# A change to a kernel

A Trainium2 kernel in raw Bass. Each change is traced through the code before it is run; then its result is given, and at the end why.

## The inputs

From the reference program:

~~~python
kernel_name = 'mk_flamingo_gated_d2_seqx_r4_4f5c08'
~~~

The reference program's inputs, by name, type and shape:

~~~text
x: float32 [8, 100, 256]
ctx_1024: float32 [8, 361, 256]
g_xattn: float32 [2]
g_ffn: float32 [2]
L0_xattn_w_ref: float32 [256, 512]
L0_xattn_b_ref: float32 [512]
L0_xattn_w_attn: float32 [256, 768]
L0_xattn_b_attn: float32 [768]
L0_xattn_w_proj: float32 [256, 256]
L0_xattn_b_proj: float32 [256]
L0_ffn_clip_x: float32 [1]
L0_ffn_clip_down: float32 [1]
L0_ffn_w_gate: float32 [704, 256]
L0_ffn_w_up: float32 [704, 256]
L0_ffn_w_down: float32 [256, 704]
L1_xattn_w_q: float32 [256, 256]
L1_xattn_b_q: float32 [256]
L1_xattn_w_k: float32 [256, 256]
L1_xattn_b_k: float32 [256]
L1_xattn_w_v: float32 [256, 256]
L1_xattn_b_v: float32 [256]
L1_xattn_w_o: float32 [256, 256]
L1_xattn_b_o: float32 [256]
L1_ffn_gate_w: float32 [256, 8]
L1_ffn_gate_b: float32 [8]
L1_ffn_w1: float32 [8, 256, 1024]
L1_ffn_b1: float32 [8, 1024]
L1_ffn_w2: float32 [8, 1024, 256]
L1_ffn_b2: float32 [8, 256]
~~~

## The kernel

This version passes the check below. Parts that the changes do not touch are left out, as marked.

~~~python
from contextlib import ExitStack
import concourse.bass as bass
from concourse import mybir
ALU = mybir.AluOpType
ACT = mybir.ActivationFunctionType
F32 = mybir.dt.float32
F16 = mybir.dt.float16
X = mybir.AxisListType.X
XY = mybir.AxisListType.XY
P = 128
WS = 16.0
MAGIC = 12582912.0
EPS = 1e-5
QMAX = 127.0
BIG = 32768.0
def flamingo(nc, x, ctx_seq, g_xattn, g_ffn,
# ... lines 17 to 20 left out
    B, T, D = x.shape
    TC = ctx_seq.shape[1]
    NT = B * T
    H = 16
    DH = D // H
    KC = D // P
    NTILE = -(-NT // P)
# ... lines 28 to 30 left out
    NI = w_gate.shape[0]
    NIB = -(-NI // P)
    LASTI = NI - (NIB - 1) * P
    E = w1.shape[0]
    DF = w1.shape[2]
    FC = DF // P
    CH = -(-TC // 3)
    CSZ = [CH, (TC - CH) // 2, (TC - CH) // 2]
    COFF = [0, CSZ[0], CSZ[0] + CSZ[1]]
    KROWS = 4 * DH
# ... lines 41 to 45 left out
    GW = HG * VW
# ... lines 47 to 56 left out
    with top:
        def sb(name, shape, dt=F32, es=top):
            return es.enter_context(nc.sbuf_tensor(name, shape, dt))
        def sem(name):
            return top.enter_context(nc.semaphore(name))
        PS = top.enter_context(nc.psum_tensor("PS", [P, 8, 512], F32))
# ... lines 63 to 66 left out
        misc = [PS[:, 5, :], PS[:, 6, :], PS[:, 7, :]]
        xr = sb("xr", [P, NTILE, D])
        xn = sb("xn", [P, NTILE, D])
        xTh = sb("xTh", [P, KC, NT], F16)
        xTl = sb("xTl", [P, KC, NT], F16)
        ident = sb("ident", [P, P])
# ... lines 73 to 79 left out
        tg = sb("tg", [P, 4])
# ... lines 81 to 85 left out
        bpr = sb("bpr", [P, 2, D])
# ... lines 87 to 98 left out
        magic = sb("magic", [P, 2])
# ... lines 100 to 110 left out
        s_dve = sem("vector_step")
# ... lines 112 to 116 left out
        s_wd = sem("wide_product_done")
        s_wh = sem("wide_high_half_done")
        s_wf = sem("wide_tile_freed")
# ... lines 120 to 122 left out
        s_mf = sem("misc_bank_freed")
# ... lines 124 to 135 left out
        s_nm = [sem(f"max_row_loaded{p}") for p in range(2)]
# ... lines 137 to 161 left out
        def pool_rstd(pool, k):
            pool.wait_ge(s_var, k + 1)
            nc.gpsimd.tensor_tensor(rstd[:, :], veps[:, :], mhalf[:, :], ALU.pow).then_inc(s_rstd, 1)
        def transpose_rows(pe, n, kc, k=None):
            for t, (t0, tn) in enumerate(TT):
                if k is not None:
                    pe.wait_ge(s_xn, k * NTILE + t + 1)
                last = nc.tensor.transpose(wide[n % 4][:, t0:t0 + tn], xn[0:tn, t, kc * P:(kc + 1) * P],
                                           ident[0:tn, 0:tn])
            last.then_inc(s_wd, 1)
        def project_T(pe, n, wh, wl, mb):
# ... lines 173 to 177 left out
            last.then_inc(s_wd, 1)
        def wide_hi(act, n, dst, bias=None):
            act.wait_ge(s_wd, n + 1)
            src = wide[n % 4][:, 0:NT]
            if bias is None:
                nc.scalar.activation(dst, src, ACT.Copy).then_inc(s_wh, 1)
            else:
                nc.scalar.activation(dst, src, ACT.Identity, bias=bias).then_inc(s_wh, 1)
        def wide_lo(dve, n, hi, dst, bias=None, nh=None):
            dve.wait_ge(s_wh, (n if nh is None else nh) + 1)
            src = wide[n % 4][:, 0:NT]
            if bias is None:
                nc.vector.tensor_tensor(dst, src, hi, ALU.subtract).then_inc(s_wf, 1)
            else:
# ... lines 192 to 197 stand in the diff
        KSa = sb("KS", [P, 2, H, S0], F16, es_att)
        KS = [KSa[0:KROWS + 1, p] for p in range(2)]
        QS = [sb(f"QS{p}", [KROWS + 1, H, T], F16, es_att) for p in range(2)]
        PT = sb("PT", [P, 4, H, T], F32, es_att)
        qh = sb("qh", [P, KC, NT], F16, es_att)
        ql = sb("ql", [P, KC, NT], F16, es_att)
        aallw = sb("aall", [P, B, D], F32, es_att)
        aall = aallw[0:T]
        mx = [sb(f"mx{p}", [T, H], F32, es_att) for p in range(2)]
        nm = [sb(f"nm{p}", [H, T], F16, es_att) for p in range(2)]
# ... lines 208 to 218 stand in the diff
        Vs = sb("Vs", [T, B, H, VW], F32, es_a)
        wah = sb("wah", [P, KC, 3 * D], F16, es_a)
        wal = sb("wal", [P, KC, 3 * D], F16, es_a)
        wrh = sb("wrh", [P, KC, D], F16, es_a)
        wrl = sb("wrl", [P, KC, D], F16, es_a)
# ... lines 224 to 310 left out
        def pe_PV(pe, j, o, h, layer, stn, mkn, nrn):
# ... lines 312 to 325 left out
            dst = pv_bank[0:GW, g * T:(g + 1) * T]
# ... lines 327 to 346 left out
        def act_hi_K(act, j, o, k, n):
# ... lines 348 to 351 left out
            nc.scalar.activation(kc_[l][p][:, 0, mb, :], misc[MBANK[UK + k]][:, 0:TC], ACT.Identity,
                                 bias=bcol[:, 2 + l, mb:mb + 1]).then_inc(s_mh, 1)
        def act_exp(act, j, o, t, layer, stn):
# ... lines 355 to 358 left out
            if layer == 0:
                kn, bias = (T, 0.0) if c == 0 else (CSZ[c - 1], ctxb[0:CSZ[c - 1], 0:1])
            else:
                kn, bias = CSZ[c], 0.0
# ... lines 363 to 412 left out
        def sp_ctx(sp, j, o):
            p = o % 2
            b = 2 * j + o
            src = ctx_seq[bass.ds(b, 1), :, :].rearrange("a t d -> (a t) d")
# ... lines 417 to 429 left out
        def sp_stack_in(sp, j, o, mb, dst, dram, own):
# ... lines 431 to 433 left out
            if own:
                src = dram[hs, :, :, bass.ds(b * T, T)].rearrange("h d s t -> (d s) h t")
            else:
                src = dram[bass.ds(b, 1), hs].rearrange("b h d s t -> (d s) (b h) t")
# ... lines 438 to 443 left out
        def sp_stack1(sp, j, o, mb, keys=True, queries=True):
# ... lines 445 to 449 left out
        with nc.Block() as block:
            @block.sync
            def _(sp):
# ... lines 453 to 493 left out
                def round0(j, u, ctx, keys, nxt):
# ... lines 495 to 501 left out
                    if ctx:
                        sp.wait_ge(s_mf, n0 + 2)
                        sp_ctx(sp, j, u + 4)
                    if keys:
                        sp.wait_ge(s_mf, n0 + 4)
                        sp_keys_out(sp, j, u + 2, 0)
                        sp.wait_ge(s_mf, n0 + 6)
# ... lines 509 to 511 left out
                    if nxt:
                        sp.wait_ge(s_mf, n1 + 1)
                        sp.dma_start(QS[1 - p][KROWS:KROWS + 1, :, :], nm[1 - p][:, :]).then_inc(s_nm[1 - p], 16)
# ... lines 515 to 517 left out
                    if nxt:
                        sp.wait_ge(s_mf, n1 + 4)
                        sp.dma_start(v1_dram[bass.ds(2 * j + u + 1, 1)].rearrange("b p n -> (b p) n"),
                                     V1s[1 - p][:, :, :, :].rearrange("p c h v -> p (c h v)")).then_inc(s_v1w[1 - p], 16)
                with sp.Fori(0, B // 2 - 2) as j:
                    for u in range(2):
# ... lines 524 to 533 stand in the diff
                nc.gpsimd.memset(xr[:, FULL, :], 0.0).then_inc(s_pad, 1)
                nc.gpsimd.memset(ident[:, :], 0.0)
                nc.gpsimd.memset(krow[:, :], WS * WS)
# ... lines 537 to 542 left out
                nc.gpsimd.memset(magic[:, 1:2], -MAGIC).then_inc(s_const, 1)
                pool.wait_ge(s_const, 1)
                nc.gpsimd.affine_select(out=ident[:, :], in_=ident[:, :], compare_op=ALU.not_equal, fill=1.0,
                                        base=0, pattern=[[-1, P]], channel_multiplier=1).then_inc(s_const, 1)
                nc.gpsimd.affine_select(out=bigid[:, :], in_=bigid[:, :], compare_op=ALU.not_equal, fill=BIG,
                                        base=0, pattern=[[-1, T]], channel_multiplier=1).then_inc(s_const, 1)
                nc.gpsimd.affine_select(out=maskv[:, 0:T], in_=maskv[:, 0:T], compare_op=ALU.is_ge, fill=-BIG,
                                        base=0, pattern=[[-1, T]], channel_multiplier=1).then_inc(s_const, 1)
# ... lines 551 to 558 left out
                def masks(j, u):
                    for g in range(H // HG):
                        hs = slice(g * HG, (g + 1) * HG)
                        pool.wait_ge(s_exp, 16 * (2 * j + u) + 4 * g + 2)
                        pool.sem_inc(s_mb, 1)
                        nc.gpsimd.affine_select(out=PT[0:T, 0, hs, :], in_=PT[0:T, 0, hs, :], compare_op=ALU.is_ge,
                                                fill=0.0, base=0, pattern=[[0, HG], [1, T]], channel_multiplier=-1)
# ... lines 566 to 574 stand in the diff
                        (bcol[:, 0, :], b_attn[0:D].rearrange("(k p) -> p k", p=P)),
                        (bcol[:, 1, :], b_attn[D:2 * D].rearrange("(k p) -> p k", p=P)),
# ... lines 577 to 582 left out
                    act.dma_start(dst, src, allow_slow_non_contiguous=k <= 4).then_inc(s_bias, 16)
                act.wait_ge(s_wr[0], 16)
                nc.scalar.activation(wah[:, :, :], r_attn, ACT.Copy, scale=WS).then_inc(s_wh8, 1)
                for kc in range(KC):
                    wide_hi(act, kc, xTh[:, kc, :])
                for dst, src in (
# ... lines 589 to 594 left out
                    act.dma_start(dst, src).then_inc(s_small, 16)
# ... lines 596 to 605 left out
                nc.scalar.activation(gwh[:, :, :], gwr[:, :, :], ACT.Copy, scale=WS).then_inc(s_wh8, 1)
                nc.scalar.activation(tg[:, :], gts[:, :], ACT.Tanh)
                nc.scalar.activation(clipt[:, :], clips[:, :], ACT.Tanh, scale=0.5).then_inc(s_tanh, 1)
                for n, dsts in ((8, (w1kh[:, 0], wvh[:, :, 1])), (9, (w1kh[:, 1], wph[:, 1]))):
                    act.wait_ge(s_wd, n + 1)
# ... lines 611 to 614 left out
                for o in range(2):
                    for kc in range(KC):
                        act_hi_T(act, 0, o, kc, 6 * o + kc)
                    for k in range(4):
# ... lines 619 to 628 stand in the diff
                                act_hi_T(act, j, u + 2, k, n0 + k)
                            else:
                                act_hi_K(act, j, u + 2, k - 2, n0 + k)
                    act_evac(act, j, u, 0)
                with act.Fori(0, B // 2 - 1) as j:
# ... lines 634 to 640 stand in the diff
                for kc in range(KC):
                    transpose_rows(pe, kc, kc, 0)
# ... lines 643 to 649 left out
                for n in range(2):
# ... lines 651 to 657 left out
                    last.then_inc(s_wd, 1)
                pe.wait_ge(s_wr[2], 64)
                for n in range(2):
                    pe.wait_ge(s_wf, 8 + n - 3)
                    for i in range(2):
                        for kc in range(KC):
                            for ob in range(KC):
                                o0 = 512 * i + kc * D + ob * P
                                last = nc.tensor.transpose(wide[(8 + n) % 4][:, o0:o0 + P],
                                                           r_l1[2 * n + i][:, ob, kc * P:(kc + 1) * P], ident[:, :])
                    last.then_inc(s_wd, 1)
# ... lines 669 to 678 left out
                for h in range(H):
                    pe_SM(pe, 0, 0, h, 0, 0)
# ... lines 681 to 687 stand in the diff
                        if t == 4:
                            pe.wait_ge(s_vsb[u], 16 * (j + 1))
                        pe_ST(pe, j, u, t, 0, 0, 0)
                        if keys and t in TKS:
                            k = TKS[t]
                            if k < 2:
                                pe_T(pe, j, u + 2, k, n0 + k)
                            else:
                                pe_K(pe, j, u + 2, k - 2, n0 + k, n0 + 1)
                        if nxt:
                            for _ in range(SMH[t]):
                                pe_SM(pe, j, u + 1, h, 0, 0)
# ... lines 700 to 705 stand in the diff
                    for i in range(4):
                        pe_PV(pe, j, u, 12 + i, 0, 0, 0, 0)
                        if nxt and i == 0:
                            pe_V(pe, j, u + 1, 0, n1 + 1)
# ... lines 710 to 721 stand in the diff
                layernorm_stats(dve)
                layernorm_rows(dve, 0)
                dve.wait_ge(s_bias, 16 * 8)
                nc.vector.tensor_scalar(brow[:, :, :], brow[:, :, :], WS, None, ALU.mult)
                nc.vector.tensor_scalar(bcol[:, :, :], bcol[:, :, :], WS, None, ALU.mult).then_inc(s_biasp, 1)
                dve.wait_ge(s_wh8, 1)
                nc.vector.scalar_tensor_tensor(out=wal[:, :, :], in0=r_attn, scalar=WS, in1=wah[:, :, :],
                                               op0=ALU.mult, op1=ALU.subtract).then_inc(s_split, 1)
# ... lines 730 to 780 left out
                def round0(j, u, keys, nxt):
                    i = 2 * j + u
                    n0 = 16 + 10 * i
                    nh0 = 12 + 6 * i
                    h = 0
                    for t in range(16):
                        if keys and t in TKS:
                            k = TKS[t]
                            if k == 2 and not (isinstance(j, int) and i < 2):
                                pass
                            if k < 2:
                                dve_lo_T(dve, j, u + 2, k, n0 + k, nh0 + k)
                            else:
                                dve_lo_K(dve, j, u + 2, k - 2, n0 + k, nh0 + k)
                        if nxt:
                            for _ in range(SMH[t]):
                                dve_max(dve, j, u + 1, h, 0, 0)
                                h += 1
                        if nxt and t == NSTEP:
                            n1 = n0 + (UN if keys else 0)
                            dve_N(dve, j, u + 1, n1)
                    if nxt:
                        for c in range(3):
                            dve_V(dve, j, u + 1, c, n1 + 1 + c)
                    dve_norm(dve, j, u, 0)
                with dve.Fori(0, B // 2 - 1) as j:
# ... lines 807 to 814 stand in the diff
        U = {name: 10 + k for k, name in enumerate(PLAN)}
        HALVES = ["a0", "a1", "q_x0", "q_x1", "q0", "q1", "o_a0", "o_a1", "m_x0", "m_x1"]
        UH = {name: 8 + k for k, name in enumerate(HALVES)}
        def W(name):
            return wide[U[name] % 4]
        def pe_free(pe, name):
            pe.wait_ge(s_wf, U[name] - 3)
        def pe_attT(pe, kc, name):
            pe_free(pe, name)
            for b in range(B):
                o0 = 512 * (b // 4) + (b % 4) * T
                last = nc.tensor.transpose(W(name)[:, o0:o0 + T], aall[:, b, kc * P:(kc + 1) * P], ident[0:T, 0:T])
            last.then_inc(s_wd, 1)
        def act_attT(act, kc, name):
            act.wait_ge(s_wd, U[name] + 1)
            src = W(name).rearrange("p (a n) -> p a n", a=2)[:, :, 0:4 * T]
            nc.scalar.activation(aTh[:, kc, :].rearrange("p (a n) -> p a n", a=2), src, ACT.Copy).then_inc(s_wh, 1)
        def dve_attT(dve, kc, name):
            dve.wait_ge(s_wh, UH[name] + 1)
            src = W(name).rearrange("p (a n) -> p a n", a=2)[:, :, 0:4 * T]
            nc.vector.tensor_tensor(aTl[:, kc, :].rearrange("p (a n) -> p a n", a=2), src,
                                    aTh[:, kc, :].rearrange("p (a n) -> p a n", a=2), ALU.subtract).then_inc(s_wf, 1)
        def pe_out_proj(pe, l, names):
            for t, (t0, tn) in enumerate(TT):
                if t % 4 == 0:
                    pe_free(pe, names[t // 4])
                o0 = (t % 4) * D
                for kc in range(KC):
                    last = split3(pe, W(names[t // 4])[0:tn, o0:o0 + D], aTh[:, kc, t0:t0 + tn],
                                  aTl[:, kc, t0:t0 + tn], wph[:, l, kc, :], wpl[:, l, kc, :], kc == 0, kc == KC - 1)
                if t % 4 == 3 or t == FULL:
# ... lines 846 to 859 stand in the diff
                o0 = (t0 % 4) * D
                ins = nc.vector.scalar_tensor_tensor(
                    out=xr[0:rows, t0:t1, :], in0=W(name)[0:rows, o0:o0 + (t1 - t0) * D].rearrange(
                        "p (t d) -> p t d", d=D), scalar=scalar[0:rows, :], in1=xr[0:rows, t0:t1, :],
                    op0=ALU.mult, op1=ALU.add)
# ... lines 865 to 867 left out
                else:
                    ins.then_inc(s_dve, 1)
                    step[0] += 1
                    dve.wait_ge(s_dve, step[0])
        def pe_max_bcast(pe, nm_, nb_, k):
            pe.wait_ge(s_am, k)
            pe_free(pe, nm_)
            nc.tensor.transpose(W(nm_)[0:1, 0:P], small[:, 2:3], ident[:, :]).then_inc(s_wd, 1)
            pe.wait_ge(s_wf, U[nm_] + 1)
            nc.tensor.matmul(W(nb_)[:, 0:1], ones[0:1, :], row1[:, :], start=True, stop=True).then_inc(s_wd, 1)
        def dve_max_bcast(dve, nm_, nb_, clip, col):
            dve.wait_ge(s_wd, U[nm_] + 1)
            nc.vector.tensor_reduce(row1[:, :], W(nm_)[0:1, 0:P], X, ALU.max).then_inc(s_wf, 1)
            dve.wait_ge(s_wd, U[nb_] + 1)
            nc.vector.tensor_scalar(small[:, col:col + 1], W(nb_)[:, 0:1], clip, None, ALU.mult).then_inc(s_wf, 1)
            dve.wait_ge(s_wf, U[nb_] + 1)
            nc.vector.reciprocal(small[:, col + 1:col + 2], small[:, col:col + 1]).then_inc(s_dve, 1)
            step[0] += 1
# ... lines 886 to 899 stand in the diff
        hid = PTf[:, 0:3, :].rearrange("p c n -> p (c n)")[:, 0:NIB * NT].rearrange("p (i n) -> p i n", i=NIB)
# ... lines 901 to 909 stand in the diff
        s_hq = sem("hidden_rounded")
# ... lines 911 to 939 stand in the diff
                    act.wait_ge(s_wd, U[f"gate{ib}"] + 1)
                    if ib >= 2:
                        act.wait_ge(s_wf, U[f"up{ib - 2}"] + 1)
                    nc.scalar.activation(th[ib % 2][0:n, :], W(f"gate{ib}")[0:n, 0:NT], ACT.Tanh,
                                         scale=fac[0:n, 0, ib:ib + 1]).then_inc(s_th, 1)
                for ib in range(NIB):
                    n = P if ib < NIB - 1 else LASTI
                    act.wait_ge(s_hq, ib + 1)
                    nc.scalar.activation(hq[0:n, ib, :], hid[0:n, ib, :], ACT.Identity, bias=magic[0:n, 1:2]
                                         ).then_inc(s_hz, 1)
            @block.tensor
            def _(pe):
                for kc in range(KC):
# ... lines 953 to 978 stand in the diff
                                            start=True, stop=True)
                last.then_inc(s_wd, 1)
                pe_max_bcast(pe, "xm", "xb", 1)
# ... lines 982 to 985 left out
                pe.wait_ge(s_wf, U["x1"] + 1)
                for ib in range(NIB):
                    n = P if ib < NIB - 1 else LASTI
                    for m, wt in (("gate", wgT), ("up", wuT)):
# ... lines 990 to 995 left out
                        last.then_inc(s_wd, 1)
                pe_max_bcast(pe, "hm", "hb", 2)
                pe_free(pe, "y1")
                for ib in range(NIB):
                    n = P if ib < NIB - 1 else LASTI
                    pe.wait_ge(s_hz, ib + 1)
                    for t, (t0, tn) in enumerate(TT):
# ... lines 1003 to 1006 left out
                        if ib == NIB - 1 and t in (3, FULL):
                            last.then_inc(s_wd, 1)
            @block.vector
            def _(dve):
                def link(ins):
                    ins.then_inc(s_dve, 1)
# ... lines 1013 to 1031 stand in the diff
                layernorm_stats(dve)
                layernorm_rows(dve, 1)
# ... lines 1034 to 1051 stand in the diff
                link(nc.vector.tensor_scalar(xn[:, :, :], xn[:, :, :], small[:, 5:6], MAGIC, ALU.mult, ALU.add))
                nc.vector.tensor_scalar(xn[:, :, :], xn[:, :, :], MAGIC + QMAX, MAGIC - QMAX - 1.0, ALU.min, ALU.max
                                        ).then_inc(s_xq, 1)
                link(nc.vector.tensor_scalar(fac[:, 0, :], wm[:, 0:NIB], small[:, 4:5], 0.5, ALU.mult, ALU.mult))
                nc.vector.tensor_scalar(fac[:, 1, :], wm[:, NIB:2 * NIB], small[:, 4:5], None, ALU.mult).then_inc(s_sc, 1)
                dve.wait_ge(s_sc, 1)
                link(nc.vector.tensor_tensor(fac[:, 2, :], fac[:, 0, :], fac[:, 1, :], ALU.mult))
                for kc in range(KC):
                    dve.wait_ge(s_wd, U[f"x{kc}"] + 1)
                    nc.vector.tensor_scalar(xTh[:, kc, :], W(f"x{kc}")[:, 0:NT], -MAGIC, None, ALU.add).then_inc(s_wf, 1)
                link(nc.vector.memset(hmx[:, :], 0.0))
                for ib in range(NIB):
# ... lines 1064 to 1069 left out
                    dve.wait_ge(s_wd, U[f"up{ib}"] + 1)
                    nc.vector.scalar_tensor_tensor(out=hid[0:n, ib, :], in0=hid[0:n, ib, :],
                                                   scalar=fac[0:n, 2, ib:ib + 1], in1=W(f"up{ib}")[0:n, 0:NT],
                                                   op0=ALU.mult, op1=ALU.mult).then_inc(s_wf, 1)
                    dve.wait_ge(s_wf, U[f"up{ib}"] + 1)
                    link(nc.vector.tensor_reduce(hmx[0:n, ib:ib + 1], hid[0:n, ib, :], X, ALU.max,
                                                 apply_absolute_value=True))
                nc.vector.tensor_reduce(small[:, 2:3], hmx[:, :], X, ALU.max).then_inc(s_am, 1)
# ... lines 1078 to 1085 left out
                for name, rows, t0, t1 in tile_groups("y0", "y1"):
                    dve.wait_ge(s_wd, U[name] + 1)
                    o0 = (t0 % 4) * D
                    ins = nc.vector.tensor_tensor(
# ... lines 1090 to 1094 left out
                    else:
                        link(ins)
                    link(nc.vector.tensor_tensor(xr[0:rows, t0:t1, :], xr[0:rows, t0:t1, :], xn[0:rows, t0:t1, :],
# ... lines 1098 to 1105 stand in the diff
        w2l = [sb(f"w2l{p}", [P, FC, D], F16, es_m) for p in range(2)]
        s_w1 = sem("expert_w1_loaded")
# ... lines 1108 to 1113 left out
        MN = 80
# ... lines 1115 to 1119 left out
        def sp_w1(sp, e):
            sp.dma_start(w1r[:, :, :], w1[bass.ds(e, 1)].rearrange("e (k p) n -> p (e k) n", p=P)).then_inc(s_w1, 16)
        def sp_w2(sp, e):
            sp.dma_start(w2r[:, :, :], w2[bass.ds(e, 1)].rearrange("e (p f) n -> p (e f) n", f=FC)).then_inc(s_w2, 16)
        def act_w1(act, e, p):
            act.wait_ge(s_w1, 16 * (e + 1))
            nc.scalar.activation(w1h[p][:, :, :, :], w1r[:, :, :].rearrange("p k (m c) -> p k c m", c=FC), ACT.Copy,
                                 scale=WS).then_inc(s_w1h, 1)
# ... lines 1128 to 1144 left out
        with nc.Block() as block:
            @block.sync
            def _(sp):
# ... lines 1148 to 1156 left out
                    sp_halves_out(sp, q_dram, (qh, ql), mb, QSLOTS, s_qw)
                sp.wait_ge(s_qw, QB + 16 * 4)
# ... lines 1159 to 1168 stand in the diff
                    if nxt:
                        sp.wait_ge(s_std, STN + NST1 * i + 6)
# ... lines 1171 to 1175 left out
                    if nxt:
                        sp.wait_ge(s_mf, MN + i + 2)
                        sp.dma_start(QS[1 - p][KROWS:KROWS + 1, :, :], nm[1 - p][:, :]).then_inc(s_nm[1 - p], 16)
# ... lines 1179 to 1186 left out
            def _(pool):
                pool_rstd(pool, 2)
            @block.scalar
            def _(act):
                for kc in range(KC):
                    wide_hi(act, U[f"q_x{kc}"], xTh[:, kc, :])
                for mb in range(KC):
                    wide_hi(act, U[f"q{mb}"], qh[:, mb, :], bcol[:, 4, mb:mb + 1])
                act_w1(act, 0, 0)
                act_w2(act, 0, 0)
                def round1(j, o, first):
                    for t in range(NST1):
                        act_exp(act, j, o, t, 1, STN)
                    act_evac(act, j, o, NBN)
                round1(0, 0, True)
                with act.Fori(0, B // 2 - 1) as j:
                    for o in (1, 2):
                        round1(j, o, False)
                round1(B // 2 - 1, 1, False)
                act_w1(act, 1, 1)
            @block.tensor
            def _(pe):
# ... lines 1209 to 1245 left out
            def _(dve):
                layernorm_stats(dve)
                layernorm_rows(dve, 2)
                for kc in range(KC):
                    wide_lo(dve, U[f"q_x{kc}"], xTh[:, kc, :], xTl[:, kc, :], None, UH[f"q_x{kc}"])
                for mb in range(KC):
                    wide_lo(dve, U[f"q{mb}"], qh[:, mb, :], ql[:, mb, :], bcol[:, 4, mb:mb + 1], UH[f"q{mb}"])
                for h in range(H):
                    dve_max(dve, 0, 0, h, 1, SMN)
                dve_N(dve, 0, 0, MN)
                dve_w1(dve, 0, 0)
                dve_w2(dve, 0, 0)
                def round1(j, o, first, nxt):
                    i = 2 * j + o
                    for h in range(H):
                        if nxt:
                            dve_max(dve, j, o + 1, h, 1, SMN)
                        if h == 1 and not first:
                            dve_norm(dve, j, o - 1, NBN)
                    if nxt:
                        dve_N(dve, j, o + 1, MN + i + 1)
                round1(0, 0, True, True)
                with dve.Fori(0, B // 2 - 1) as j:
                    for o in (1, 2):
                        round1(j, o, False, True)
                round1(B // 2 - 1, 1, False, False)
                dve_norm(dve, B // 2 - 1, 1, NBN)
                dve_w1(dve, 1, 1)
        lg = sb("lg", [P, NTILE, E])
        sc = sb("sc", [P, NTILE, E])
        rk = sb("rk", [P, NTILE, E])
        red = sb("red", [P, NTILE])
        cmp_ = sb("cmp", [P, NTILE, E, E])
# ... lines 1279 to 1285 stand in the diff
                    for k in range(2))
        af = aallw[:, :, :].rearrange("p b d -> p (b d)")
        rr = [af[:, 0:NT], af[:, NT:2 * NT], qh[:, :, :].rearrange("p k n -> p (k n)").bitcast(F32)]
# ... lines 1289 to 1301 left out
        with nc.Block() as block:
            @block.sync
            def _(sp):
                def round_w(e, first, second):
                    if first:
                        sp.wait_ge(s_w1l, e + 2)
                        sp_w1(sp, e + 2)
                    if second:
                        sp.wait_ge(s_w2l, e + 1)
                        sp_w2(sp, e + 1)
                with sp.Fori(0, E // 2 - 1) as j:
                    for u in range(2):
                        round_w(2 * j + u, True, True)
                round_w(E - 2, False, True)
                for t, (t0, tn) in enumerate(TT):
                    sp.wait_ge(s_ya, YB + NTILE * (E - 1) + t + 1)
                    sp.dma_start(of[t0:t0 + tn, :], xr[0:tn, t, :]).then_inc(s_out, 16)
                sp.wait_ge(s_out, 16 * NTILE)
            @block.gpsimd
            def _(pool):
                nc.gpsimd.memset(low[:, :, :], 1.0).then_inc(s_low, 1)
                pool.wait_ge(s_low, 1)
                nc.gpsimd.affine_select(out=low[:, :, :], in_=low[:, :, :], compare_op=ALU.is_gt, fill=0.0, base=0,
                                        pattern=[[1, E], [-1, E]], channel_multiplier=0).then_inc(s_low, 1)
                pool_rstd(pool, 3)
                def lows(j, u, n0):
                    for f in range(FC):
                        n = n0 + f
                        pool.wait_ge(s_hh, n + 1)
                        nc.gpsimd.tensor_tensor(hTl[u][:, f, :], rr[f % 3][:, :], hTh[u][:, f, :], ALU.subtract
                                                ).then_inc(s_hl, 1)
                with pool.Fori(0, E // 2) as j:
                    for u in range(2):
                        lows(j, u, FC * (2 * j + u))
            @block.scalar
            def _(act):
                for kc in range(KC):
                    act_attT(act, kc, f"o_a{kc}")
                for kc in range(KC):
                    wide_hi(act, U[f"m_x{kc}"], xTh[:, kc, :])
                act.wait_ge(s_lg, 1)
                nc.scalar.activation(sc[:, :, :], lg[:, :, :], ACT.Exp).then_inc(s_ex, 1)
                def highs(e, q):
                    for f in range(FC):
                        act.wait_ge(s_r, FC * e + f + 1)
                        nc.scalar.activation(hTh[q][:, f, :], rr[f % 3][:, :], ACT.Copy).then_inc(s_hh, 1)
                highs(0, 0)
                with act.Fori(0, E // 2 - 1) as j:
                    for u in range(2):
                        highs(2 * j + u + 1, 1 - u)
                        act_w1(act, 2 * j + u + 2, u)
                        act_w2(act, 2 * j + u + 1, 1 - u)
                highs(E - 1, 1)
                act_w2(act, E - 1, 1)
            @block.tensor
            def _(pe):
# ... lines 1358 to 1419 left out
            def _(dve):
                def link(ins):
                    ins.then_inc(s_dve, 1)
                    step[0] += 1
                    dve.wait_ge(s_dve, step[0])
# ... lines 1425 to 1434 left out
                for rows, t0, t1 in ((P, 0, FULL), (LAST, FULL, NTILE)):
                    ins = nc.vector.scalar_tensor_tensor(
# ... lines 1437 to 1516 left out
~~~

## The check

Each version is built for the chip and then run in the instruction-level simulator with its race detector on. The run must end, and the outputs must be finite and agree with the reference within bounds. A version can fail by a data race, a semaphore race, a deadlock, NaN or inf, wrong values, a read of memory that it has not written, or a refusal by the build. The simulator fills memory that was never written with NaN and refuses most reads of bytes that still belong to an earlier tile.

## Change 1, to the kernel above

~~~diff
--- before.py
+++ after.py
@@ -192,6 +192,14 @@
                 nc.vector.scalar_tensor_tensor(out=dst, in0=src, scalar=bias, in1=hi, op0=ALU.add,
                                                op1=ALU.subtract).then_inc(s_wf, 1)
         step = [0]
+        def dve_bias_in(dve, l):
+            nc.vector.tensor_scalar(bpr[:, l, :], bpr[:, l, :], tg[:, l:l + 1], None, ALU.mult).then_inc(s_dve, 1)
+            step[0] += 1
+            dve.wait_ge(s_dve, step[0])
+            nc.vector.tensor_tensor(xr[:, :, :], xr[:, :, :], bpr[:, l:l + 1, :].to_broadcast([P, NTILE, D]),
+                                    ALU.add).then_inc(s_dve, 1)
+            step[0] += 1
+            dve.wait_ge(s_dve, step[0])
         es_att = top.enter_context(ExitStack())
         bigid = sb("bigid", [T, T], F16, es_att)
         maskv = sb("maskv", [T, 2 * T], F16, es_att)
@@ -208,11 +216,29 @@
         rden = sb("rden", [T, H], F32, es_att)
         pvs = sb("pvs", [GW, H // HG * T], F32, es_att)
         Vc = [sb(f"Vc{p}", [CH, 3, H, VS], F32, es_att) for p in range(2)]
+        RD = max(NI, 2 * TC)
+        share = sb("share", [P, 2 * NIB * D + KC * RD], F32, es_att)
+        rg, ru = (share[:, m * NIB * D:(m + 1) * NIB * D].rearrange("p (i d) -> p i d", i=NIB) for m in range(2))
+        rd_ = share[:, 2 * NIB * D:].rearrange("p (k n) -> p k n", k=KC)
+        cn = [rg[0:CH, 3 * p:3 * p + 3, :] for p in range(2)]
+        kc_ = [[r[:, :, :].rearrange("p a d -> p (a d)")[:, p * 2 * TC:(p + 1) * 2 * TC].bitcast(F16).rearrange(
+            "p (s k t) -> p s k t", s=2, k=KC) for p in range(2)] for r in (ru, rd_)]
+        kfree = KSa[:, 0, :, :].rearrange("p h s -> p (h s)")
+        wgT, wuT = (kfree[:, m * KC * NI:(m + 1) * KC * NI].rearrange("p (k i) -> p k i", k=KC) for m in range(2))
+        wdT = kfree[:, 2 * KC * NI:2 * KC * NI + NIB * D].rearrange("p (i d) -> p i d", i=NIB)
+        wm = sb("wm", [P, 2 * NIB + KC], F32, es_att)
+        winv = sb("winv", [P, 2 * NIB + KC], F32, es_att)
+        WPIECES = ([(m, kc, ibs) for m in range(2) for kc in range(KC) for ibs in ((0, 1, 2, 3), (4, 5))]
+                   + [(2, 0, ibs) for ibs in ((0, 1), (2, 3), (4, 5))])
+        s_fw = sem("block_weights_loaded")
+        s_fm = sem("block_weight_maxima_taken")
+        s_fs = sem("block_weight_scales_made")
+        s_fq = sem("block_weights_rounded")
+        s_ft = sem("block_weights_turned")
+        s_fc = sem("block_weights_in_fp16")
         es_a = es_att.enter_context(ExitStack())
-        cn = [sb(f"cn{p}", [CH, 3, D], F32, es_a) for p in range(2)]
         cTh = [sb(f"cTh{p}", [P, KC, TC], F16, es_a) for p in range(2)]
         cTl = [sb(f"cTl{p}", [P, KC, TC], F16, es_a) for p in range(2)]
-        kc_ = [[sb(f"kc{l}{p}", [P, 2, KC, TC], F16, es_a) for p in range(2)] for l in range(2)]
         V1s = [xn[0:CH, :, :].rearrange("p t d -> p (t d)")[:, p * 3 * H * VW:(p + 1) * 3 * H * VW].rearrange(
             "p (c h v) -> p c h v", c=3, h=H) for p in range(2)]
         skh, skl = aTh, aTl
@@ -524,10 +550,16 @@
                         round0(j, u, True, True, True)
                 for u in range(2):
                     round0(B // 2 - 2, u, False, True, True)
-                round0(B // 2 - 1, 0, False, False, True)
                 for p in range(2):
                     for l in range(2):
                         sp.wait_ge(s_kw[l][p], KW * B // 2)
+                FI = (NIB - 1) * P
+                for dst, src in ((rg, w_gate), (ru, w_up)):
+                    sp.dma_start(dst[:, 0:NIB - 1, :], src[0:FI, :].rearrange("(i p) d -> p i d", p=P)).then_inc(s_fw, 16)
+                    sp.dma_start(dst[0:LASTI, NIB - 1, :], src[FI:NI, :]).then_inc(s_fw, 16)
+                sp.dma_start(rd_[:, :, 0:NI], w_down.rearrange("(k p) n -> p k n", p=P)).then_inc(s_fw, 16)
+                round0(B // 2 - 1, 0, False, False, True)
+                for p in range(2):
                     sp.wait_ge(s_v1w[p], 16 * B // 2)
             @block.gpsimd
             def _(pool):
@@ -566,9 +598,11 @@
                         nc.gpsimd.affine_select(out=PT[0:T, 1, hs, :], in_=PT[0:T, 1, hs, :],
                                                 compare_op=ALU.not_equal, fill=0.0, base=0,
                                                 pattern=[[0, HG], [-1, T]], channel_multiplier=1).then_inc(s_msk, 1)
-                with pool.Fori(0, B // 2) as j:
+                with pool.Fori(0, B // 2 - 1) as j:
                     for u in range(2):
                         masks(j, u)
+                masks(B // 2 - 1, 0)
+                masks(B // 2 - 1, 1)
             @block.scalar
             def _(act):
                 for k, (dst, src) in enumerate((
@@ -619,10 +653,23 @@
                         act_hi_K(act, 0, o, k, 6 * o + 2 + k)
                 act.wait_ge(s_wf, 10)
                 act.wait_ge(s_split, 2)
-                def round0(j, u, keys):
+                def rounding(k):
+                    if k == 0:
+                        act.wait_ge(s_fs, 1)
+                    if k < 2 * NIB:
+                        r, ib = (rg, ru)[k // NIB], k % NIB
+                        n = P if ib < NIB - 1 else LASTI
+                        piece = r[0:n, ib, :]
+                    else:
+                        n, piece = P, rd_[:, k - 2 * NIB, 0:NI]
+                    nc.scalar.activation(piece, piece, ACT.Identity, bias=magic[0:n, 0:1],
+                                         scale=winv[0:n, k:k + 1]).then_inc(s_fq, 1)
+                def round0(j, u, keys, weights=False):
                     n0 = 16 + 10 * (2 * j + u)
                     for t in range(16):
                         act_exp(act, j, u, t, 0, 0)
+                        if weights and t < 2 * NIB + KC:
+                            rounding(t)
                         if keys and t in TKS:
                             k = TKS[t]
                             if k < 2:
@@ -634,7 +681,7 @@
                     for u in range(2):
                         round0(j, u, True)
                 for u in range(2):
-                    round0(B // 2 - 1, u, False)
+                    round0(B // 2 - 1, u, False, u == 1)
             @block.tensor
             def _(pe):
                 pe.wait_ge(s_const, 5)
@@ -681,7 +728,22 @@
                 pe_N(pe, 0, 0, 0, 15, 15)
                 pe.wait_ge(s_kr, 32)
                 pe.wait_ge(s_mf, 16)
-                def round0(j, u, keys, nxt):
+                def turning(k):
+                    m, kc, ibs = WPIECES[k]
+                    if k >= 3:
+                        pe.wait_ge(s_fc, k - 2)
+                    pe.wait_ge(s_fq, min((m + 1) * NIB, 2 * NIB) if m < 2 else 2 * NIB + KC)
+                    for i, ib in enumerate(ibs):
+                        n = P if ib < NIB - 1 else LASTI
+                        if m < 2:
+                            last = nc.tensor.transpose(misc[k % 3][:, i * P:i * P + n],
+                                                       (rg, ru)[m][0:n, ib, kc * P:(kc + 1) * P], ident[0:n, 0:n])
+                        else:
+                            for q in range(KC):
+                                last = nc.tensor.transpose(misc[k % 3][0:n, i * D + q * P:i * D + (q + 1) * P],
+                                                           rd_[:, q, ib * P:ib * P + n], ident[:, :])
+                    last.then_inc(s_ft, 1)
+                def round0(j, u, keys, nxt, weights=False):
                     n0 = 16 + 10 * (2 * j + u)
                     h = 0
                     for t in range(16):
@@ -700,6 +762,8 @@
                                 h += 1
                         if t >= 4:
                             pe_PV(pe, j, u, t - 4, 0, 0, 0, 0)
+                        if weights and t >= 11:
+                            turning(t - 11)
                         if nxt and t == NSTEP:
                             n1 = n0 + (UN if keys else 0)
                             pe_N(pe, j, u + 1, 0, n1, n1 - 1)
@@ -710,12 +774,15 @@
                     if nxt:
                         for c in (1, 2):
                             pe_V(pe, j, u + 1, c, n1 + 1 + c)
+                    if weights:
+                        for k in range(5, len(WPIECES)):
+                            turning(k)
                     pe_turn(pe, j, u, 0)
                 with pe.Fori(0, B // 2 - 1) as j:
                     for u in range(2):
                         round0(j, u, True, True)
                 round0(B // 2 - 1, 0, False, True)
-                round0(B // 2 - 1, 1, False, False)
+                round0(B // 2 - 1, 1, False, False, True)
             @block.vector
             def _(dve):
                 dve.wait_ge(s_x, 32)
@@ -807,8 +874,37 @@
                     for u in range(2):
                         round0(j, u, True, True)
                 round0(B // 2 - 1, 0, False, True)
+                nc.vector.memset(wm[:, :], 1.0).then_inc(s_fm, 1)
+                dve.wait_ge(s_fm, 1)
+                dve.wait_ge(s_fw, 16 * 5)
+                for r, base in ((rg, 0), (ru, NIB)):
+                    nc.vector.tensor_reduce(wm[:, base:base + NIB - 1], r[:, 0:NIB - 1, :], X, ALU.max,
+                                            apply_absolute_value=True)
+                    nc.vector.tensor_reduce(wm[0:LASTI, base + NIB - 1:base + NIB], r[0:LASTI, NIB - 1:NIB, :], X,
+                                            ALU.max, apply_absolute_value=True)
+                nc.vector.tensor_reduce(wm[:, 2 * NIB:], rd_[:, :, 0:NI], X, ALU.max,
+                                        apply_absolute_value=True).then_inc(s_fm, 1)
+                dve.wait_ge(s_fm, 2)
+                nc.vector.tensor_scalar(wm[:, :], wm[:, :], 1.0 / QMAX, None, ALU.mult).then_inc(s_fm, 1)
+                dve.wait_ge(s_fm, 3)
+                nc.vector.reciprocal(winv[:, :], wm[:, :]).then_inc(s_fs, 1)
+                dve_bias_in(dve, 0)
+                for k, (m, kc, ibs) in enumerate(WPIECES):
+                    dve.wait_ge(s_ft, k + 1)
+                    if m < 2:
+                        c0, c1 = ibs[0] * P, min(NI, (ibs[-1] + 1) * P)
+                        last = nc.vector.tensor_scalar((wgT, wuT)[m][:, kc, c0:c1], misc[k % 3][:, 0:c1 - c0], -MAGIC,
+                                                       None, ALU.add)
+                    elif ibs[-1] < NIB - 1:
+                        last = nc.vector.tensor_scalar(wdT[:, ibs[0]:ibs[-1] + 1, :].rearrange("p i d -> p (i d)"),
+                                                       misc[k % 3][:, 0:2 * D], -MAGIC, None, ALU.add)
+                    else:
+                        nc.vector.tensor_scalar(wdT[:, ibs[0], :], misc[k % 3][:, 0:D], -MAGIC, None, ALU.add)
+                        last = nc.vector.tensor_scalar(wdT[0:LASTI, ibs[1], :], misc[k % 3][0:LASTI, D:2 * D], -MAGIC,
+                                                       None, ALU.add)
+                    last.then_inc(s_fc, 1)
                 round0(B // 2 - 1, 1, False, False)
-        PLAN = (["a0", "a1", "p0", "p1", "g0", "g1", "u0", "u1", "d0", "d1", "sd", "xm", "xb", "x0", "x1"]
+        PLAN = (["a0", "a1", "p0", "p1", "sd", "xm", "xb", "x0", "x1"]
                 + [f"{m}{ib}" for ib in range(NIB) for m in ("gate", "up")]
                 + ["hm", "hb", "y0", "y1", "q_x0", "q_x1", "q0", "q1",
                    "o_a0", "o_a1", "o_p0", "o_p1", "m_x0", "m_x1", "rt", "ct", "b0", "b1"])
@@ -846,14 +942,6 @@
                     last.then_inc(s_wd, 1)
         def tile_groups(name0, name1):
             return [(name0, P, 0, 4), (name1, P, 4, FULL), (name1, LAST, FULL, NTILE)]
-        def dve_bias_in(dve, l):
-            nc.vector.tensor_scalar(bpr[:, l, :], bpr[:, l, :], tg[:, l:l + 1], None, ALU.mult).then_inc(s_dve, 1)
-            step[0] += 1
-            dve.wait_ge(s_dve, step[0])
-            nc.vector.tensor_tensor(xr[:, :, :], xr[:, :, :], bpr[:, l:l + 1, :].to_broadcast([P, NTILE, D]),
-                                    ALU.add).then_inc(s_dve, 1)
-            step[0] += 1
-            dve.wait_ge(s_dve, step[0])
         def dve_residual(dve, names, scalar):
             for name, rows, t0, t1 in tile_groups(*names):
                 dve.wait_ge(s_wd, U[name] + 1)
@@ -886,14 +974,6 @@
             dve.wait_ge(s_dve, step[0])
         es_a.close()
         es_f = es_att.enter_context(ExitStack())
-        rg = sb("rg", [P, NIB, D], F32, es_f)
-        ru = sb("ru", [P, NIB, D], F32, es_f)
-        rd_ = sb("rd_", [P, KC, NI], F32, es_f)
-        wgT = sb("wgT", [P, KC, NI], F16, es_f)
-        wuT = sb("wuT", [P, KC, NI], F16, es_f)
-        wdT = sb("wdT", [P, NIB, D], F16, es_f)
-        wm = sb("wm", [P, 2 * NIB + KC], F32, es_f)
-        winv = sb("winv", [P, 2 * NIB + KC], F32, es_f)
         dgd = sb("dgd", [P, KC, P], F32, es_f)
         sdb = sb("sdb", [P, D], F32, es_f)
         th = [sb(f"th{k}", [P, NT], F32, es_f) for k in range(2)]
@@ -901,9 +981,6 @@
         hq = sb("hq", [P, NIB, NT], F16, es_f)
         fac = sb("fac", [P, 4, NIB], F32, es_f)
         hmx = sb("hmx", [P, NIB], F32, es_f)
-        s_fw = sem("block_weights_loaded")
-        s_fs = sem("block_weight_scales_made")
-        s_fq = sem("block_weights_rounded")
         s_am = sem("row_maxima_taken")
         s_sc = sem("scale_made")
         s_th = sem("tanh_made")
@@ -911,29 +988,10 @@
         s_hz = sem("hidden_in_fp16")
         s_xq = sem("rows_rounded")
         with nc.Block() as block:
-            @block.sync
-            def _(sp):
-                FI = (NIB - 1) * P
-                for dst, src in ((rg, w_gate), (ru, w_up)):
-                    sp.dma_start(dst[:, 0:NIB - 1, :], src[0:FI, :].rearrange("(i p) d -> p i d", p=P)).then_inc(s_fw, 16)
-                    sp.dma_start(dst[0:LASTI, NIB - 1, :], src[FI:NI, :]).then_inc(s_fw, 16)
-                sp.dma_start(rd_[:, :, :], w_down.rearrange("(k p) n -> p k n", p=P)).then_inc(s_fw, 16)
-            @block.gpsimd
-            def _(pool):
-                pool_rstd(pool, 1)
             @block.scalar
             def _(act):
                 for kc in range(KC):
                     act_attT(act, kc, f"a{kc}")
-                act.wait_ge(s_fs, 1)
-                for r, base in ((rg, 0), (ru, NIB)):
-                    for ib in range(NIB):
-                        n = P if ib < NIB - 1 else LASTI
-                        nc.scalar.activation(r[0:n, ib, :], r[0:n, ib, :], ACT.Identity, bias=magic[0:n, 0:1],
-                                             scale=winv[0:n, base + ib:base + ib + 1]).then_inc(s_fq, 1)
-                for k in range(KC):
-                    nc.scalar.activation(rd_[:, k, :], rd_[:, k, :], ACT.Identity, bias=magic[:, 0:1],
-                                         scale=winv[:, 2 * NIB + k:2 * NIB + k + 1]).then_inc(s_fq, 1)
                 act.wait_ge(s_sc, 1)
                 for ib in range(NIB):
                     n = P if ib < NIB - 1 else LASTI
@@ -953,26 +1011,6 @@
                     pe_attT(pe, kc, f"a{kc}")
                 pe.wait_ge(s_wf, U["a1"] + 1)
                 pe_out_proj(pe, 0, ("p0", "p1"))
-                for m, r, base in (("g", rg, 0), ("u", ru, NIB)):
-                    pe.wait_ge(s_fq, base + NIB)
-                    for kc in range(KC):
-                        pe_free(pe, f"{m}{kc}")
-                        for ib in range(NIB):
-                            n = P if ib < NIB - 1 else LASTI
-                            last = nc.tensor.transpose(W(f"{m}{kc}")[:, ib * P:ib * P + n],
-                                                       r[0:n, ib, kc * P:(kc + 1) * P], ident[0:n, 0:n])
-                        last.then_inc(s_wd, 1)
-                pe.wait_ge(s_fq, 2 * NIB + KC)
-                for ib in range(NIB):
-                    n = P if ib < NIB - 1 else LASTI
-                    name = f"d{ib // 4}"
-                    if ib % 4 == 0:
-                        pe_free(pe, name)
-                    for k in range(KC):
-                        o0 = (ib % 4) * D + k * P
-                        last = nc.tensor.transpose(W(name)[0:n, o0:o0 + P], rd_[:, k, ib * P:ib * P + n], ident[:, :])
-                    if ib in (3, NIB - 1):
-                        last.then_inc(s_wd, 1)
                 pe_free(pe, "sd")
                 for k in range(KC):
                     last = nc.tensor.matmul(W("sd")[:, k * P:(k + 1) * P], ones[:, :], dgd[:, k, :],
@@ -1013,19 +1051,8 @@
                     step[0] += 1
                     dve.wait_ge(s_dve, step[0])
                 link(nc.vector.memset(small[:, :], 0.0))
-                nc.vector.memset(wm[:, :], 1.0)
-                dve_bias_in(dve, 0)
                 for kc in range(KC):
                     dve_attT(dve, kc, f"a{kc}")
-                dve.wait_ge(s_fw, 16 * 5)
-                for r, base in ((rg, 0), (ru, NIB)):
-                    nc.vector.tensor_reduce(wm[:, base:base + NIB - 1], r[:, 0:NIB - 1, :], X, ALU.max,
-                                            apply_absolute_value=True)
-                    nc.vector.tensor_reduce(wm[0:LASTI, base + NIB - 1:base + NIB], r[0:LASTI, NIB - 1:NIB, :], X,
-                                            ALU.max, apply_absolute_value=True)
-                link(nc.vector.tensor_reduce(wm[:, 2 * NIB:], rd_[:, :, :], X, ALU.max, apply_absolute_value=True))
-                link(nc.vector.tensor_scalar(wm[:, :], wm[:, :], 1.0 / QMAX, None, ALU.mult))
-                nc.vector.reciprocal(winv[:, :], wm[:, :]).then_inc(s_fs, 1)
                 for k in range(KC):
                     nc.vector.tensor_scalar(dgd[:, k, :], ident[:, :], wm[:, 2 * NIB + k:2 * NIB + k + 1], None, ALU.mult)
                 dve_residual(dve, ("p0", "p1"), tgs[:, 0:1])
@@ -1034,18 +1061,6 @@
                 dve.wait_ge(s_xn, 2 * NTILE)
                 nc.vector.tensor_reduce(small[:, 2:3], xn[:, :, :], XY, ALU.max, apply_absolute_value=True
                                         ).then_inc(s_am, 1)
-                for m, wt in (("g", wgT), ("u", wuT)):
-                    for kc in range(KC):
-                        dve.wait_ge(s_wd, U[f"{m}{kc}"] + 1)
-                        nc.vector.tensor_scalar(wt[:, kc, :], W(f"{m}{kc}")[:, 0:NI], -MAGIC, None, ALU.add
-                                                ).then_inc(s_wf, 1)
-                dve.wait_ge(s_wd, U["d0"] + 1)
-                nc.vector.tensor_scalar(wdT[:, 0:4, :].rearrange("p i d -> p (i d)"), W("d0")[:, 0:4 * D], -MAGIC, None,
-                                        ALU.add).then_inc(s_wf, 1)
-                dve.wait_ge(s_wd, U["d1"] + 1)
-                nc.vector.tensor_scalar(wdT[:, 4, :], W("d1")[:, 0:D], -MAGIC, None, ALU.add)
-                nc.vector.tensor_scalar(wdT[0:LASTI, 5, :], W("d1")[0:LASTI, D:2 * D], -MAGIC, None, ALU.add
-                                        ).then_inc(s_wf, 1)
                 dve.wait_ge(s_wd, U["sd"] + 1)
                 nc.vector.tensor_copy(sdb[:, :], W("sd")[:, 0:D]).then_inc(s_wf, 1)
                 dve_max_bcast(dve, "xm", "xb", clipt[:, 0:1], 4)
@@ -1098,8 +1113,8 @@
                                                  ALU.add))
         es_f.close()
         es_m = es_att.enter_context(ExitStack())
-        w1r = sb("w1r", [P, KC, DF], F32, es_m)
-        w2r = sb("w2r", [P, FC, D], F32, es_m)
+        w1r = share[:, 0:KC * DF].rearrange("p (k n) -> p k n", k=KC)
+        w2r = share[:, KC * DF:KC * DF + FC * D].rearrange("p (f n) -> p f n", f=FC)
         w1h = [sb(f"w1h{p}", [P, KC, FC, P], F16, es_m) for p in range(2)]
         w1l = [sb(f"w1l{p}", [P, KC, FC, P], F16, es_m) for p in range(2)]
         w2h = [sb(f"w2h{p}", [P, FC, D], F16, es_m) for p in range(2)]
@@ -1159,10 +1174,10 @@
                 for o in range(2):
                     for mb in range(KC):
                         sp_stack1(sp, 0, o, mb, keys=False)
+                sp.wait_ge(s_mf, MN + 1)
+                sp.dma_start(QS[0][KROWS:KROWS + 1, :, :], nm[0][:, :]).then_inc(s_nm[0], 16)
                 sp.wait_ge(s_w1l, 1)
                 sp_w1(sp, 1)
-                sp.wait_ge(s_mf, MN + 1)
-                sp.dma_start(QS[0][KROWS:KROWS + 1, :, :], nm[0][:, :]).then_inc(s_nm[0], 16)
                 def round1(j, u, keys, nxt):
                     p = u % 2
                     i = 2 * j + u
@@ -1279,7 +1294,7 @@
         eqq = sb("eqq", [P, NTILE, E, E])
         low = sb("low", [P, E, E])
         cs = sb("cs", [P, NTILE, E])
-        cT = sb("cT", [E, NT])
+        cT = xn[0:E, :, :].rearrange("p t d -> p (t d)")[:, 0:NT]
         hA = PTf.rearrange("p c n -> p (c n)").bitcast(F16)
         hB = KSa[:, :, :, :].rearrange("p a h s -> p (a h s)")
         hTh, hTl = ([h_[:, k * FC * NT:(k + 1) * FC * NT].rearrange("p (f n) -> p f n", f=FC) for h_ in (hA, hB)]
~~~

### Trace

**Step 1. Hunks in order.**
- `dve_bias_in` moves above the first block. It touches `bpr`, `tg`, `xr`, `s_dve` and `step`.
- `share` is new. `rg`, `ru`, `rd_`, `cn` and `kc_` become views of it. `wgT`, `wuT` and `wdT` become views of `KSa[:, 0]`. `wm`, `winv`, `WPIECES` and six `s_f*` semaphores are declared early.
- SP: five weight DMAs go before the tail `round0(B // 2 - 1, 0, ...)`, after the `s_kw` waits.
- Pool: the last `masks` trip is peeled.
- ACT: `rounding(k)` runs in the last round, with `s_fs` and `s_fq`.
- PE: `turning(k)` runs in the last round, on `misc[k % 3]`, with `s_fq`, `s_fc` and `s_ft`.
- DVE: maxima, scales, bias and piece evacuation go before the last round.
- `PLAN` loses g0, g1, u0, u1, d0 and d1. The old allocations in `es_f` go.
- Second block: the sync body, the gpsimd body, ACT rounding, PE weight transposes and DVE weight work are removed.
- `w1r` and `w2r` become views of `share`. `sp_w1(sp, 1)` moves after the `nm` DMA. `cT` becomes a view of `xn`.

**Step 2. The weight DMAs against `cn` and `kc_`.**
Could the load into `rg` overwrite context rows still being read? SP first runs `sp.wait_ge(s_kw[l][p], KW * B // 2)` for both l and p, so every key store out of `kc_` has completed. Those stores read what `act_hi_K` wrote, which came from PE products of `cTh`/`cTl`, which came from the transposes of `cn`. The last reads of `cn` therefore precede the wait by data dependence. The loop gives keys to batches u+2, and the last keyed rounds are those of `B // 2 - 2`, already issued before the wait. The value is reachable, and this suspicion closes.

**Step 3. ACT `rounding`.**
The indices are t = 0..13, since 2·NIB + KC is 14 when NIB = 6 (`WPIECES` and `wdT[0:LASTI, 5, :]` fit that). k = 0 waits for `s_fs` ≥ 1. k = 5 covers the short block with `n = LASTI`. k = 12 and 13 take `rd_`. There are 14 increments of `s_fq`, matching the PE's final threshold `2 * NIB + KC`. `s_fs` comes from `reciprocal`, which DVE reaches after `round0(..., 0)` and the `s_fw` wait of 80. SP issues those five DMAs before its own tail round, so there is no cycle here.

**Step 4. PE `turning` and the DVE pieces.**
There are 8 + 3 = 11 pieces. At t = 11, k = 0 needs `s_fq` ≥ 6, reached by ACT after its t = 5 exponential. At t = 14, k = 3 needs `s_fc` ≥ 1, which DVE gives after `s_ft` ≥ 1. At t = 15, k = 4 has m = 1 and needs `s_fq` ≥ 12, after ACT's t = 11; the PE has already issued its score product for that step. k = 5..10 follow after the PVs. k = 8 needs 14, reached at ACT's t = 13. DVE handles pieces 0..10 before its last `round0`, which has neither keys nor nxt and only calls `dve_norm`. So nothing in steps 11..15 is visibly waiting for that round. No cycle shows.

**Step 5. Bank reuse in `misc`.**
k = 3 reuses bank 0 only after `s_fc` ≥ 1, and k = 10 reuses bank 1 after `s_fc` ≥ 8. The first three uses carry no `s_fc` wait. Does an older reader of those banks remain? DVE's `dve_V` readings for the last batch precede the memset and reductions in DVE's strict FIFO, with waits on `s_fm` 1, 2 and 3 between, before `s_fs`; ACT then waits for `s_fs`, and PE for `s_fq`. That chain covers them. The banks are 512 floats, four 128-wide blocks or two D = 256 rows, so widths fit.

**Step 6. `wgT` over `KSa[:, 0]`.**
The last batch uses p = 1. DVE's first write follows `s_ft` ≥ 1, raised by a PE transpose issued after all score products of the p = 0 round, and the Trainium skill (TensorE: Matmul & The Clock Gate) says matmuls complete in program order. The old readers are finished.

**Step 7. `dve_bias_in` in the first block.**
It reads `bpr` and `tg`, a DMA'd buffer and a tanh output. Which DVE wait covers them in this block lies in left-out lines, so this stays open.

**Step 8. Removed bodies of the second block.**
The sync body's work reappears in step 2's DMAs, ACT's in `rounding`, PE's in `turning`, and DVE's in the pieces. The removed gpsimd body was:
`pool_rstd(pool, 1)`.
Where does it reappear? The new pool tail of the first block ends with `masks(B // 2 - 1, 0)` and `masks(B // 2 - 1, 1)`, followed at once by `@block.scalar`. The new second block opens with `with nc.Block() as block:` and then `@block.scalar`. The next pool calls are `pool_rstd(pool, 2)` and `pool_rstd(pool, 3)` in later blocks. Call number 1 is nowhere.

**Step 9. Who needs it.**
The second block's DVE still runs `layernorm_stats(dve)` then `layernorm_rows(dve, 1)`. `pool_rstd` computes `rstd` from `veps` and gives `.then_inc(s_rstd, 1)` once per layernorm. After the first layernorm `s_rstd` is 1, and call 1 made it 2. The body of `layernorm_rows` is left out, but `s_rstd` is the sole signal attached to `rstd`, and layernorm 1 needs count 2. Could the pool's next call supply it? `pool_rstd(pool, 2)` first does `pool.wait_ge(s_var, 3)`. `s_var` is 2 after the second statistics; the third come from DVE's next block, behind the stuck DVE. Pool waits for DVE and DVE for pool.

**Step 10. Remaining places.**
With six names removed, `U` renumbers consistently because waits use names. `dgd` reads `wm`, complete since the first block. `cT` over `xn` and the `share` views of `w1r` come after the second block.

**Step 11. Weighing.**
The lost `pool_rstd(pool, 1)` is met on every schedule: DVE should stop at `layernorm_rows(dve, 1)` with `s_rstd` at 1, with PE waiting in `pe_max_bcast` for `s_am`. The open point of step 7 would be met earlier but is only possible. The forecast is a deadlock.

Verdict before the run: it deadlocks (chance of passing: 4 in 100).

### Result

The version failed with a data race.

~~~text
RaceCondition: Single-core race (core 0)
READ(dgd) without proper synchronization with prior op WRITE(dgd) which is DVE instruction #329, but this READ is only synchronized with DVE instructions through #328.
Prior Instruction I-3103 : DVE TensorScalarPtr out=[dt.float32@dgd_set:[[256, 128], [1, 128]]] in=[dt.float32@ident_set:[[128, 128], [1, 128]], dt.float32@wm_set+12:[[14, 128], [1, 1]]] op0=AluOpType.mult reverse0=False op1=AluOpType.bypass reverse1=False apply_transpose=False is_tensor_scalar_addr=False is_scalar_tensor_tensor=False is_tensor_tensor_scan=False negate_second_output=False 
Current Instruction I-2956 :  PE Matmult wait:S[wide_tile_freed]>=11 out=[dt.float32@PS_set+2048:[[4096, 128], [1, 128]]] in=[dt.float32@dgd_set:[[256, 128], [1, 128]], dt.float32@ones_set:[[128, 128], [1, 128]]] start_tensor_calc=True stop_tensor_calc=True tile_size=(128, 128) tile_position=(0, 0) 
~~~

## Trying a fix

The PE matmul into `W("sd")` reads `dgd`, whose first write is DVE #329; PE is synchronized only through #328. `PLAN` now puts "sd" at 14, so `pe_free` waits for `wide_tile_freed` >= 11, the evacuation of "a0". Both `dgd` writes follow the "a1" evacuation, count 12. At the old index 20 the threshold was 17, behind them. The six removed names set this off. PE needs a wait that implies the `dgd` writes; a count raised by them does, and `s_fs`, which rests at 1, serves. Two other slips need mending: step 8's lost `pool_rstd(pool, 1)`, and `wgT`, `wuT` and `wdT` overwriting partition `KROWS` of `KSa[:, 0]`, which likely holds the `krow` constant `WS * WS` that layer 1 reads again. That row is refilled after "y1".

~~~diff
--- before.py
+++ after.py
@@ -989,4 +989,7 @@
         s_xq = sem("rows_rounded")
         with nc.Block() as block:
+            @block.gpsimd
+            def _(pool):
+                pool_rstd(pool, 1)
             @block.scalar
             def _(act):
@@ -1013,4 +1016,5 @@
                 pe_out_proj(pe, 0, ("p0", "p1"))
                 pe_free(pe, "sd")
+                pe.wait_ge(s_fs, 1 + KC)
                 for k in range(KC):
                     last = nc.tensor.matmul(W("sd")[:, k * P:(k + 1) * P], ones[:, :], dgd[:, k, :],
@@ -1055,5 +1059,6 @@
                     dve_attT(dve, kc, f"a{kc}")
                 for k in range(KC):
-                    nc.vector.tensor_scalar(dgd[:, k, :], ident[:, :], wm[:, 2 * NIB + k:2 * NIB + k + 1], None, ALU.mult)
+                    nc.vector.tensor_scalar(dgd[:, k, :], ident[:, :], wm[:, 2 * NIB + k:2 * NIB + k + 1], None, ALU.mult
+                                            ).then_inc(s_fs, 1)
                 dve_residual(dve, ("p0", "p1"), tgs[:, 0:1])
                 layernorm_stats(dve)
@@ -1112,4 +1117,5 @@
                     link(nc.vector.tensor_tensor(xr[0:rows, t0:t1, :], xr[0:rows, t0:t1, :], xn[0:rows, t0:t1, :],
                                                  ALU.add))
+                link(nc.vector.memset(KSa[KROWS:KROWS + 1, 0, :, :], WS * WS))
         es_f.close()
         es_m = es_att.enter_context(ExitStack())
~~~

The PE waits for `s_fs` at `1 + KC`, which DVE reaches without needing "sd", so the race closes without a cycle. The restored pool call supplies the second `s_rstd`. The memset follows the wait for "y1", after PE's last weight read, and precedes the next block. The risks are the left-out stacking code, the inferred contents of the constant row, and the shifted wide tiles or `cT` over `xn` in later blocks. A pass is more likely than not. Chance of passing: 76 in 100.

The patched version passed the check.

The pass confirms that the three repairs together satisfy the check (not run on a chip). The wait at `1 + KC` cures the race; its only excess is that the first "sd" matmul also waits for the second `dgd` write. Nothing of the change is given up. Neither the pool call nor the memset was tested alone, and the memset rests on left-out lines about `krow`. A refill by DVE in the next block would also have to be ordered before PE's first product that reads the row.

## Why change 1 failed

The rule comes from the message and the code: a PE read of `dgd` needs a wait that implies DVE's write of it. In the old `PLAN` the count that "sd" needed was reachable only after DVE had freed g0, g1 and u0, all behind the `dgd` writes, so those waits carried the ordering by accident. On a chip, the Trainium skill (Trainium Architecture — The Big Picture) calls unsynchronized access by independent engines a real hazard.

The trace in hindsight. Step 10 drew too much from "`U` renumbers consistently because waits use names": the names keep the tile bookkeeping consistent, but not the order of other buffers that a wait happened to cover. Its sentence on `wm` is true, but it checked the input of `dgd`, not its reader on PE. Comparing the value of `pe_free(pe, "sd")` before and after with the DVE order attT a0, attT a1, `dgd` would have shown the race. The strongest `s_wf` wait that PE meets before the read is the earlier `pe.wait_ge(s_wf, U["a1"] + 1)`, a count of 12, and it too stops short of the `dgd` writes. Step 8 listed the removed bodies by work moved, not by the waits that left with them.

The missing `pool_rstd(pool, 1)` of steps 8 and 9 is, by the printed code, a second fault, and the patched version restores it. The deadlock that step 11 forecast is not what the run reported, and it was not run alone; it rests on the wait for `s_rstd` in the left-out body of `layernorm_rows`. On PE the race comes first.

Step 6 looked only at earlier readers. `wgT` covers all partitions of `KSa[:, 0]`, including row `KROWS`, whose constant the second attention likely still needs. The patched version refills the row; without that, wrong values are likely (not run).

To carry over. When entries leave a numbered plan whose waits are computed from the index, recompute each remaining wait's value and list every buffer that the old, larger count or the removed waits ordered by accident. When a buffer is overlaid, also look for constants in it that are read later.
